# A change to a kernel

A Trainium2 kernel in raw Bass. Each change is traced through the code before it is run; then its result is given, and at the end why.

## The inputs

From the reference program:

~~~python
kernel_name = 'mk_metaformer_d1_conv_nchw256_r4_a9059a'
~~~

The reference program's inputs, by name, type and shape:

~~~text
x: float32 [32, 64, 16, 16]
L0_conv_weight: float32 [64, 1, 3, 3]
L0_conv_bias: float32 [64]
L0_conv_scl_in: float32 [64]
L0_conv_srarh_shift: float32 [64]
L0_conv_pad_fill = 0.0
L0_ffn_W_gat: float32 [64, 16]
L0_ffn_att_src: float32 [4, 4]
L0_ffn_att_dst: float32 [4, 4]
L0_ffn_b_gat: float32 [16]
L0_ffn_ln_gamma: float32 [16]
L0_ffn_ln_beta: float32 [16]
L0_ffn_W1: float32 [4, 64, 128]
L0_ffn_b1: float32 [4, 128]
L0_ffn_W2: float32 [4, 128, 64]
L0_ffn_b2: float32 [4, 64]
L0_ffn_edge_index: int32 [2, 262144]
~~~

## The kernel

This version passes the check below. Parts that the changes do not touch are left out, as marked.

~~~python
import concourse.bass as bass
from concourse import mybir
from contextlib import ExitStack
F32 = mybir.dt.float32
I32 = mybir.dt.int32
ALU = mybir.AluOpType
ACT = mybir.ActivationFunctionType
AX = mybir.AxisListType
P = 128
B, C, S = 32, 64, 256
SIDE = 16
NODES = B * S
EDGES = 262144
COLS = EDGES // P
TILES = NODES // P
HALF = B // 2
TOK = HALF * S
CH = 512
NCH = TOK // CH
PAIRS = TOK // P
HEADS, EXP = 4, 4
HE = HEADS * EXP
HID = 2 * C
SRC_BITS = 13
KEY_ONE = 0x20000000
ROW = HE + HEADS
ST = HEADS + HEADS + HE
TC = 32
PAIRW = 2 * TC
NPAIR = COLS // PAIRW
SLOTS = 4
QUADW = SLOTS * TC
NQUAD = COLS // QUADW
RAWC = PAIRW
BLK = 64
NBLK = COLS // BLK
SHARES = (COLS // 4, COLS * 3 // 8, COLS // 2, COLS // 2 + 16, COLS // 2 + 64, COLS * 9 // 16, COLS * 5 // 8,
          COLS * 3 // 4, COLS * 7 // 8, COLS)
NARROW = 3
EARLY_CHUNKS = 5
CHUNK_STAGES = 11
EARLY, MIDDLE = 4, 11
NSAMP = NBLK - 1
SROW = NSAMP + 2
FOUND_HALF = 33
SPLIT1, SPLIT2 = 16, 24
CARRY_AFTER = 24
GROUP = 8
NGROUP = TILES // GROUP + 1
def paired(tile):
    return 2 * (tile % PAIRS) + tile // PAIRS
DROPPED = 9000.0
KEY_END = 2.0 ** -55
BIG = 1.0e30
MAGIC = 12582912.0
FAR = 1 << 20
LN1_EPS, LN2_EPS, LN3_EPS = 1e-6, 1e-5, 1e-5
SLOPE = 0.2
LOG_COLS = 11
LOG_EDGES = 18
def build(nc, A, out):
    ctx = ExitStack()
    with ctx:
        def sb(name, shape, dt=F32):
            return ctx.enter_context(nc.sbuf_tensor(name, shape, dt))
        def sem(name):
            return ctx.enter_context(nc.semaphore(name))
        def dram(name, shape, dt=F32):
            return nc.dram_tensor(name, shape, dt).ap()
# ... lines 70 to 83 left out
        SP_ = SIDE + 2
# ... lines 85 to 87 left out
        LEVELS_T = list(range(LOG_COLS + 1, LOG_EDGES + 1))
        PASSES = 2 * len(LEVELS_T)
        SCALE_SLOT = PASSES - NCH // 2
        ROWS_SLOT = SCALE_SLOT - 2
        MOVES, at = [], LOG_COLS * (LOG_COLS + 1) // 2 % 2
# ... lines 93 to 97 left out
        SORTED = at
        keys = [sb("keys0", [P, COLS]), sb("keys1", [P, COLS])]
# ... lines 100 to 133 left out
        block_i = sb("block_i", [P, TILES + 1], I32)
        place = sb("place", [P, TILES + 1])
        first = sb("first", [P, TILES + 1])
        bad = vtok[:, :, :]
        empty = sb("empty", [P, TILES])
        void = sb("void", [P, TILES])
        scat_f = sb("scat_f", [P, 2, TILES])
        scat_i = sb("scat_i", [P, 2, TILES], I32)
        prev = sb("prev", [P, 1], I32)
        share = sb("share", [P, 16])
        limits = sb("limits", [P, 4, len(SHARES) - 1])
        group_i = sb("group_i", [P, NGROUP], I32)
        group_f = sb("group_f", [P, 2, NGROUP])
        border = sb("border", [P, 4])
        flags = sb("flags", [P, 4])
        pairs_f = sb("pairs_f", [1, 3])
        pairs_i = sb("pairs_i", [1, 2], I32)
        choice_i = sb("choice_i", [1, 1], I32)
        dfirst_i = sb("dfirst_i", [P, 1], I32)
        cidx_f = sb("cidx_f", [P, 1])
        cidx_i = sb("cidx_i", [P, 1], I32)
        dfirst = sb("dfirst", [P, HEADS])
        ident = sb("ident", [P, P])
        blockmean = sb("blockmean", [P, P])
        centring = sb("centring", [P, P])
        taps = sb("taps", [P, 9, P])
        gathered.append(taps[:, :, :].rearrange("p k n -> p (k n)")[:, 0:TC * ROW].rearrange("p (t r) -> p t r", r=ROW))
        hidden = [taps[:, :, :].rearrange("p k n -> p (k n)")[:, TC * ROW:TC * ROW + CH], sb("hidden1", [P, CH])[:, :]]
        ones = sb("ones", [P, P])
        halves = sb("halves", [P, 2])
        shift1 = sb("shift1", [P, P])
        shift2 = sb("shift2", [P, P])
# ... lines 166 to 182 left out
        psum = [ctx.enter_context(nc.psum_tensor(f"ps{n}", [P, 512], F32)) for n in range(8)]
        tr_ps = psum[0:4]
        ps_centre, ps_var, ps_conv, ps_h = psum[4:8]
        dests = keys[SORTED][:, :]
        onehot = [keys[1 - SORTED][:, n * GROUP * P:(n + 1) * GROUP * P] for n in range(2)]
# ... lines 188 to 191 left out
        zeros = same
        NH4 = TILES * HEADS
        nt = [keys[1][:, n * NH4:(n + 1) * NH4].rearrange("p (t h) -> p t h", h=HEADS) for n in range(8)]
        n16 = [ln2[:, n * TILES * HE:(n + 1) * TILES * HE].rearrange("p (t h e) -> p t h e", h=HEADS, e=EXP)
               for n in range(4)]
        gates = found_flat[:, 0:NH4].rearrange("p (e a h) -> p e a h", e=EXP, a=PAIRS)
        nsm = [found_flat[:, NH4 + n * TILES:NH4 + (n + 1) * TILES] for n in range(8)]
        tri, tri2 = (found_flat[:, 1024 + n * 768:1024 + (n + 1) * 768].rearrange("p (a t h) -> p a t h", a=3, h=HEADS)
                     for n in range(2))
        CHN = HEADS * (1 + EXP)
        cx = sb("cx", [P, 4, CHN])
        ct = found_flat[0:CHN, 0:12 * P].rearrange("p (a b) -> p a b", a=12)
        cback = sb("cback", [P, ST])
        names = ("edges_in x_in conv_in chan_in shifts_ready pad_in gat_in rows_in w1_in b1_in w2_in b2_in consts pool made "
                 "taps_made dve signs_ready keys_out keys_moved banks_moved ln1_centred ln1_squared ln1_var "
                 "ln1_std ln1_scale spread_ready acc_out refill_begun padded_ready conv_done x1_ready ln2_centred ln2_squared ln2_ready h_done "
                 "h_used vtok_ready vtok_std table_ready rows_out adst_out keysort_out sorted_ready counted total choice_ready "
                 "shared_in shared width width_max pairs_ready dests_ready dests_out border_ready border_moved border_used onehot "
                 "sampled sampled_used dve_after edge_step  states_out "
                 "block_ready found_in0 found_in1 dfirst_in places_ready first_ready ends_ps idx_ready "
                 "zeros_ready zeros_out heads_out neutral_ready neutral_out gath0 gath1 gath2 gath3 early_index head_in0 head_in1 "
                 "diffs_ready weights_ready state_ready state_out0 state_out1 "
                 "carry_x carry_t carry_diff carry_w carry_c carry_b carry_row carry_out carry_in carry_idx last_in0 last_in1 "
                 "hid_ps hid_ready ex_ps ex_ready node_diff node_w node_var node_std top_ready top_exp "
                 "gated out_ps final out_done").split()
        s = {n: sem(n) for n in names}
        block = ctx.enter_context(nc.Block())
        @block.sync
        def _(sp):
            for n in range(2):
                sp.dma_start(keys[n][:, :].bitcast(I32), A["edge_index"][n].rearrange("(p t) -> p t", p=P)) \
                  .then_inc(s["edges_in"], 16)
            for h in range(2):
                sp.dma_start(x_sb[h * C:(h + 1) * C, :].rearrange("p (b s) -> p b s", b=HALF),
                             A["x"][h * HALF:(h + 1) * HALF].rearrange("b c i j -> c b (i j)")) \
                  .then_inc(s["x_in"], 16)
            for h in range(2):
                rows = slice(h * C, (h + 1) * C)
# ... lines 230 to 248 left out
            sp.dma_start(b2[:, :], A["b2"].rearrange("(a e) c -> a (e c)", a=1)).then_inc(s["b2_in"], 16)
            sp.wait_ge(s["zeros_ready"], 1)
            state_rows = state_d.rearrange("(p t) h -> p (t h)", p=P).rearrange("p (a t) -> p a t", a=ST)
            for rows, n, done in ((heads_d.rearrange("(p t) h -> p (t h)", p=P).rearrange("p (a t) -> p a t", a=HEADS),
# ... lines 253 to 255 left out
                sp.dma_start(rows, zeros[:, :].rearrange("p (a t) -> p a t", a=1).broadcast_to([P, n, COLS])) \
                  .then_inc(s[done], 16)
            sp.wait_ge(s["neutral_ready"], 1)
            sp.dma_start(carry_d.rearrange("(p t) s -> p (t s)", p=P), neutral).then_inc(s["neutral_out"], 16)
            sp.wait_ge(s["table_ready"], 1)
            for h in range(2):
# ... lines 262 to 264 left out
            sp.wait_ge(s["sorted_ready"], 1)
            sp.dma_start(keys_d, keys[SORTED][:, :].bitcast(I32)).then_inc(s["keysort_out"], 16)
            keys_line = keys_d.rearrange("p t -> (p t)")
            sp.wait_ge(s["keysort_out"], 16)
            sp.wait_ge(s["choice_ready"], 1)
            choice = sp.value_load(choice_i[0:1, 0:1], min_val=0, max_val=len(SHARES) - 1)
            for n, width in enumerate(SHARES):
                with sp.If(choice == n):
                    sp.dma_start(keys[1 - SORTED][:, 0:width].bitcast(I32),
                                 keys_line[0:P * width].rearrange("(p t) -> p t", p=P)).then_inc(s["shared_in"], 16)
                    with nc.allow_non_contiguous_dma(reason="one key of each partition"):
                        sp.dma_start(prev[1:P, :], keys_line[0:(P - 1) * width]
                                     .rearrange("(p t) -> p t", p=P - 1)[:, width - 1:width]).then_inc(s["shared_in"], 16)
                with sp.Else():
                    pass
            sp.wait_ge(s["dests_ready"], 1)
            sp.dma_start(dests_d, dests).then_inc(s["dests_out"], 16)
            sp.wait_ge(s["pairs_ready"], 1)
            pairs = sp.value_load(pairs_i[0:1, 0:1], min_val=1, max_val=NPAIR)
            sp.wait_ge(s["heads_out"], 16 * TILES)
            heads_v = heads_d.rearrange("(p t) h -> p t h", p=P)
            state_v = state_d.rearrange("(p t) s -> p t s", p=P)
# ... lines 287 to 304 left out
            sp.sem_inc(s["states_out"], 1)
            sp.wait_ge(s["carry_out"], 16)
            for h in range(2):
                sp.dma_start(carried[:, h:TILES:2, :],
                             carry_d[h * NODES // 2:(h + 1) * NODES // 2].rearrange("(q p) s -> p q s", p=P)) \
                  .then_inc(s["carry_in"], 16)
            for c in range(NCH):
                sp.wait_ge(s["final"], c + 1)
# ... lines 313 to 318 left out
        def _(pool):
            steps = [0]
            def settle(ins):
                steps[0] += 1
                ins.then_inc(s["pool"], 1)
                pool.wait_ge(s["pool"], steps[0])
# ... lines 325 to 343 left out
            settle(pool.affine_select(out=shift1[:, :], in_=shift1[:, :], compare_op=ALU.not_equal, fill=1.0, base=-1,
                                      pattern=[[-1, P]], channel_multiplier=1))
            pool.tensor_tensor(centring[:, :], ident[:, :], blockmean[:, :], ALU.subtract).then_inc(s["made"], 1)
            pool.wait_ge(s["conv_in"], 32)
            pool.wait_ge(s["made"], 1)
# ... lines 349 to 351 left out
            settle(pool.memset(neutral, 0.0))
            pool.memset(neutral.rearrange("p (t s) -> p t s", s=ST)[:, :, 0:HEADS], -BIG).then_inc(s["neutral_ready"], 1)
            pool.wait_ge(s["neutral_ready"], 1)
            half_b, inv_b = half_s[:, 0:1], pow_i[:, 1:2].bitcast(F32)
            def round_down(value):
                settle(pool.tensor_scalar(qb, value, 1.0, MAGIC, ALU.mult, ALU.add))
                settle(pool.tensor_scalar(qb, qb, 1.0, -MAGIC, ALU.mult, ALU.add))
                settle(pool.tensor_tensor(qc, value, qb, ALU.subtract))
                settle(pool.tensor_scalar(qc, qc, 0.0, None, ALU.is_lt))
                settle(pool.tensor_tensor(qb, qb, qc, ALU.subtract))
            def requantise(c):
                cs = slice(c * CH, (c + 1) * CH)
                a = qa[c % 2]
                pool.wait_ge(s["acc_out"], c + 1)
                settle(pool.tensor_scalar(a, a, 32768.0, 2.0 ** -16, ALU.add, ALU.mult))
                round_down(a)
# ... lines 368 to 370 left out
                settle(pool.tensor_scalar(a, a, 32768.0, 0.0, ALU.min, ALU.max))
                round_down(a)
                settle(pool.tensor_scalar(a, qb, half_b, inv_b, ALU.add, ALU.mult))
                round_down(a)
                settle(pool.tensor_scalar(qb, qb, 255.0, -32.0, ALU.min, ALU.add))
                pool.tensor_tensor(x_sb[:, cs], x_sb[:, cs], qb, ALU.add).then_inc(s["x1_ready"], 1)
                pool.wait_ge(s["x1_ready"], c + 1)
            pool.wait_ge(s["shifts_ready"], 1)
            for c in range(NCH):
                requantise(c)
            node_bound, edge_bound, block_bound = (pool.to_reg(n - 1) for n in (NODES, EDGES, P * NBLK))
            def gather_rows(u, begin=0, end=TC):
                for t in range(begin, end):
                    pool.indirect_dma_start(out=gathered[u][:, t, :], out_offset=None, in_=rows_d,
                                            in_offset=bass.IndirectOffsetOnAxis(ap=index[u][:, t:t + 1], axis=0),
                                            bounds_check=node_bound, oob_is_err=False).then_inc(s[f"gath{u}"], 16)
            pool.wait_ge(s["rows_out"], 32)
            pool.wait_ge(s["early_index"], 1)
            gather_rows(0)
            gather_rows(1)
            pool.wait_ge(s["adst_out"], 32)
            pool.wait_ge(s["idx_ready"], 1)
            pool.indirect_dma_start(out=dfirst[:, :], out_offset=None, in_=adst_d,
                                    in_offset=bass.IndirectOffsetOnAxis(ap=dfirst_i[:, :], axis=0),
                                    bounds_check=node_bound, oob_is_err=False).then_inc(s["dfirst_in"], 16)
            gather_rows(2)
            gather_rows(3, 0, SPLIT1)
            dest_blocks = dests_d.rearrange("p (a b) -> (p a) b", b=BLK)
            pool.wait_ge(s["dests_out"], 16)
            pool.wait_ge(s["block_ready"], 1)
            pool.wait_ge(s["neutral_out"], 16)
            for t in range(TILES + 1):
                pool.indirect_dma_start(out=found[:, t, :], out_offset=None, in_=dest_blocks,
                                        in_offset=bass.IndirectOffsetOnAxis(ap=block_i[:, t:t + 1], axis=0),
                                        bounds_check=block_bound, oob_is_err=False) \
                    .then_inc(s[f"found_in{t // FOUND_HALF}"], 16)
            gather_rows(3, SPLIT1, SPLIT2)
            pool.wait_ge(s["zeros_out"], 16)
            pool.wait_ge(s["places_ready"], 1)
            for t in range(TILES):
                pool.indirect_dma_start(out=heads_d, in_=adst[:, paired(t), :], in_offset=None,
                                        out_offset=bass.IndirectOffsetOnAxis(ap=scat_i[:, 0, t:t + 1], axis=0),
                                        bounds_check=edge_bound, oob_is_err=False).then_inc(s["heads_out"], 16)
            gather_rows(3, SPLIT2, TC)
            chunks = pool.value_load(pairs_i[0:1, 1:2], min_val=1, max_val=2 * NPAIR)
            with pool.Fori(0, NQUAD - 1) as i:
                with pool.If(i * SLOTS + SLOTS < chunks):
                    for v in range(SLOTS):
                        with pool.If(i * SLOTS + (SLOTS + v) < chunks):
                            pool.wait_ge(s["state_ready"], i * SLOTS + (v + 2))
                            pool.sem_inc(s["refill_begun"], 1)
                            gather_rows(v)
                        with pool.Else():
                            pass
                with pool.Else():
                    pass
            pool.wait_ge(s["states_out"], 1)
            for t in range(TILES):
                if t == CARRY_AFTER:
                    pool.wait_ge(s["neutral_out"], 16)
                    pool.wait_ge(s["carry_row"], 1)
                    pool.indirect_dma_start(out=carry_d, in_=cback[:, :], in_offset=None,
                                            out_offset=bass.IndirectOffsetOnAxis(ap=cidx_i[:, :], axis=0),
                                            bounds_check=node_bound, oob_is_err=False).then_inc(s["carry_out"], 16)
                tile = t % 2 * PAIRS + t // 2
                pool.indirect_dma_start(out=last_rows[:, t, :], out_offset=None, in_=state_d,
                                        in_offset=bass.IndirectOffsetOnAxis(ap=scat_i[:, 1, tile:tile + 1], axis=0),
                                        bounds_check=edge_bound, oob_is_err=False).then_inc(s[f"last_in{t // PAIRS}"], 16)
        @block.tensor
        def _(pe):
            T = nc.tensor
# ... lines 442 to 458 left out
            with pe.Fori(0, NCH) as i:
# ... lines 460 to 462 left out
                pe.wait_ge(s["ln1_squared"], i + 2)
                pe.wait_ge(s["ln1_std"], i + 1)
                for j in range(CH // P):
                    last = T.matmul(ps_var[:, 2 * j:2 * j + 2], square[:, j * P:(j + 1) * P], halves[:, :],
# ... lines 467 to 471 left out
            def conv(c):
                pe.wait_ge(s["padded_ready"], c + 1)
                if c >= 1:
                    pe.wait_ge(s["acc_out"], c)
                for k in range(9):
                    last = T.matmul(ps_conv[:, :], taps[:, k, :],
                                    padded[c % 2][:, :, k // 3:k // 3 + SIDE, k % 3:k % 3 + SIDE],
                                    start=(k == 0), stop=(k == 8))
                last.then_inc(s["conv_done"], 1)
            def spread(bank, scales):
                for j in range(CH // P):
                    for h in range(2):
                        last = T.matmul(bank[h * C:(h + 1) * C, j * P:(j + 1) * P], scales(j, h).broadcast_to([P, C]),
                                        ident[:, :], start=True, stop=True)
                last.then_inc(s["spread_ready"], 1)
            def spread1(c):
                pe.wait_ge(s["ln1_scale"], 1)
                if c >= 1:
                    pe.wait_ge(s["padded_ready"], c)
                spread(ps_var, lambda j, h: std1[:, 1, c * 8 + 2 * j + h:c * 8 + 2 * j + h + 1])
            def norm2(c):
                pe.wait_ge(s["x1_ready"], c + 1)
                if c == 0:
                    pe.wait_ge(s["ln1_std"], NCH + 1)
                T.matmul(ps_centre[:, :], centring[:, :], x_sb[:, c * CH:(c + 1) * CH], start=True, stop=True) \
                    .then_inc(s["ln2_centred"], 1)
                pe.wait_ge(s["ln2_squared"], c + 1)
                if c >= 1:
                    pe.wait_ge(s["h_used"], c)
                for j in range(CH // P):
# ... lines 502 to 504 left out
                    last = T.matmul(ps_h[:, o + 2 * HE:o + 2 * HE + 2], square2[:, j * P:(j + 1) * P], halves[:, :],
                                    start=True, stop=True)
                last.then_inc(s["h_done"], 1)
            for c in range(EARLY_CHUNKS):
                spread1(c)
# ... lines 510 to 512 left out
            for n in range(PASSES):
# ... lines 514 to 528 left out
                if SCALE_SLOT - 1 <= n < PASSES - 1:
                    pe.wait_ge(s["table_ready"], 1)
                    for c in range((n - SCALE_SLOT + 1) * 2, (n - SCALE_SLOT + 1) * 2 + 2):
                        if c >= 4:
                            pe.wait_ge(s["ln2_ready"], c - 3)
                        spread(psum[4 + c % 4], lambda j, h: vtok[:, 0, 8 * c + 2 * j + h:8 * c + 2 * j + h + 1])
            pe.wait_ge(s["counted"], 1)
# ... lines 536 to 541 left out
            def experts_run(begin, end):
                for k in range(begin * EXP, end * EXP):
                    c, h, e = k // (2 * EXP), k // EXP % 2, k % EXP
                    if k >= 2:
                        pe.wait_ge(s["hid_ready"], k - 1)
                    T.matmul(psum[k % 2][:, :], w1[:, h, e, :], ln2[:, c * CH:(c + 1) * CH], start=True, stop=True) \
                        .then_inc(s["hid_ps"], 1)
                    if k >= 1:
                        expert_out(k - 1)
# ... lines 551 to 592 left out
        def _(act):
            N = nc.scalar
            act.wait_ge(s["signs_ready"], 1)
            act.sem_inc(s["ln1_squared"], 1)
            act.sem_inc(s["ln1_std"], 1)
# ... lines 598 to 604 left out
            def conv_out(c):
                act.wait_ge(s["conv_done"], c + 1)
                if c == 0:
                    act.wait_ge(s["chan_in"], 16 * 6)
                if c >= 2:
                    act.wait_ge(s["x1_ready"], c - 1)
                N.activation(qa[c % 2], ps_conv[:, :], ACT.Identity, bias=chan[:, 0:1]).then_inc(s["acc_out"], 1)
            def centre2(c):
                act.wait_ge(s["ln2_centred"], c + 1)
                N.activation(ln2[:, c * CH:(c + 1) * CH], ps_centre[:, :], ACT.Copy)
                N.activation(square2, ps_centre[:, :], ACT.Square).then_inc(s["ln2_squared"], 1)
# ... lines 616 to 677 left out
        def _(dve):
            V = nc.vector
            done = [0]
            def link(ins):
                done[0] += 1
                ins.then_inc(s["dve"], 1)
                dve.wait_ge(s["dve"], done[0])
# ... lines 685 to 732 left out
                def end(ins):
                    link(ins) if signal is None else ins.then_inc(s[signal], 1)
# ... lines 735 to 752 left out
            def norm1(c):
# ... lines 754 to 758 left out
                if c >= 2:
                    dve.wait_ge(s["conv_done"], c - 1)
                V.tensor_tensor(padded[c % 2][:, :, 1:1 + SIDE, 1:1 + SIDE],
                                centred[:, cs].rearrange("p (b r c) -> p b r c", b=2, r=SIDE),
                                ps_var[:, :].rearrange("p (b r c) -> p b r c", b=2, r=SIDE), ALU.mult) \
                 .then_inc(s["padded_ready"], 1)
                dve.wait_ge(s["padded_ready"], c + 1)
            def round_down(dst, scratch, value, scalar, op):
                link(V.tensor_scalar(scratch, value, scalar, MAGIC, op, ALU.add))
                link(V.tensor_scalar(scratch, scratch, MAGIC, None, ALU.subtract))
                link(V.scalar_tensor_tensor(out=dst, in0=value, scalar=scalar, in1=scratch, op0=op, op1=ALU.is_lt))
                link(V.tensor_tensor(dst, scratch, dst, ALU.subtract))
            def norm2(c):
                cs = slice(c * CH, (c + 1) * CH)
                dve.wait_ge(s["spread_ready"], NCH + c + 1)
                V.tensor_tensor(ln2[:, cs], ln2[:, cs], psum[4 + c % 4][:, :], ALU.mult).then_inc(s["ln2_ready"], 1)
                dve.wait_ge(s["ln2_ready"], c + 1)
            def keep_rows(c):
                dve.wait_ge(s["h_done"], c + 1)
                hp = ps_h[:, 0:CH // P * (2 * HE + 2)].rearrange("p (j n) -> p j n", n=2 * HE + 2)
                for h in range(2):
                    ts = slice(8 * c + h, 8 * c + 8, 2)
                    V.tensor_copy(table[:, ts, 0:HE], hp[:, :, h * HE:(h + 1) * HE])
                    ins = V.tensor_copy(vtok[:, 0, ts], hp[:, :, 2 * HE + h])
                ins.then_inc(s["h_used"], 1)
            def attention_terms():
# ... lines 785 to 796 left out
                V.tensor_reduce(adst[:, :, :], prod[1].rearrange("p (t h e) -> p t h e", h=HEADS, e=EXP),
                                AX.X, ALU.add).then_inc(s["table_ready"], 1)
            def move(n):
                c = EARLY_CHUNKS + n // 2
# ... lines 801 to 813 left out
            def stage_moved(n, src, dst, k, j, signal=None):
                for half in range(2):
                    last_bank = 4 if half == 1 else 3 if j == COLS // 2 else 2
                    dve.wait_ge(s["banks_moved"], 4 * n + last_bank)
                    stage(src, dst, k, j, signal, half)
            def last_stage(src, dst, k, level):
                for half in range(2):
                    stage(src, dst, k, 1, None, half)
                    hs = slice(half * COLS // 2, (half + 1) * COLS // 2)
                    V.tensor_scalar(dst[:, hs], dst[:, hs], signs[:, level - LOG_COLS:level + 1 - LOG_COLS], None, ALU.mult) \
                     .then_inc(s["keys_out"], 1)
# ... lines 825 to 853 left out
                        stage(keys[at], keys[1 - at], k, 1 << bit)
                    at = 1 - at
                assert MOVES[n][0] == at and MOVES[n][1] == 1 - at
                move(n)
                n, at = n + 1, 1 - at
                for bit in range(LOG_COLS - 1, -1, -1):
                    if bit == LOG_COLS - 1:
                        stage_moved(n - 1, keys[at], keys[1 - at], None, 1 << bit)
                    elif bit == 0 and level < LOG_EDGES:
                        last_stage(keys[at], keys[1 - at], None, level)
                    else:
                        stage(keys[at], keys[1 - at], None, 1 << bit, None if bit else "sorted_ready")
                    at = 1 - at
            assert at == SORTED
            dve.wait_ge(s["sorted_ready"], 1)
            sk = keys[at][:, :].bitcast(I32)
            other = keys[1 - at][:, :].bitcast(I32)
            link(V.tensor_scalar(keys[1 - at][:, :], keys[at][:, :], KEY_END, None, ALU.is_lt, ALU.add,
                                 accum_out=share[:, 1:2]))
            V.tensor_copy(share[:, 0:1], share[:, 1:2]).then_inc(s["counted"], 1)
            V.tensor_copy(share[:, 2:3], signs_i[:, 7:8])
            dve.wait_ge(s["total"], 1)
            link(V.tensor_copy(share[:, 3:4], ps_conv[:, 0:1]))
            V.tensor_scalar(limits[:, 3, :], limits[:, 0, :], share[:, 3:4], None, ALU.is_lt, ALU.add,
                            accum_out=share[:, 5:6])
            link(V.scalar_tensor_tensor(out=limits[:, 2, :], in0=limits[:, 0, :], scalar=share[:, 3:4], in1=limits[:, 1, :],
                                        op0=ALU.is_lt, op1=ALU.mult, accum_out=share[:, 4:5]))
            V.tensor_scalar(share[:, 7:8], share[:, 4:5], float(SHARES[0]), None, ALU.add)
            V.tensor_copy(choice_i[:, :], share[0:1, 5:6]).then_inc(s["choice_ready"], 1)
            dve.wait_ge(s["choice_ready"], 1)
            choice = dve.value_load(choice_i[0:1, 0:1], min_val=0, max_val=len(SHARES) - 1)
            width = srow[:, SROW - 1:SROW]
            own = keys[1 - at]
            def take_share(W):
                col = column[:, 0:W]
                dve.wait_ge(s["shared_in"], 16 * 2)
                own_i = own[:, 0:W].bitcast(I32)
                kept = sources[:, 0:W].bitcast(F32)
# ... lines 892 to 894 left out
                for u in range(2):
                    ins = V.tensor_scalar(index[u][:, :], own_i[:, u * TC:(u + 1) * TC], NODES - 1, None, ALU.bitwise_and)
                ins.then_inc(s["early_index"], 1)
                dve.wait_ge(s["neutral_out"], 16)
                dve.wait_ge(s["zeros_out"], 16)
                for u in range(2):
                    dve.wait_ge(s[f"state_out{u}"], 16)
# ... lines 902 to 906 left out
                link(V.tensor_tensor(kept[:, RAWC:W], own[:, RAWC:W], own[:, RAWC - 1:W - 1], ALU.not_equal))
                link(V.tensor_tensor(kept[:, RAWC:W], kept[:, RAWC:W], real[:, RAWC:W], ALU.mult))
                link(V.tensor_tensor_scan(times[:, 0:W], ones[:, 0:1].broadcast_to([P, W]), kept, 0.0, ALU.mult, ALU.add))
                V.tensor_copy(srow[:, SROW - 1:SROW], times[:, W - 1:W]).then_inc(s["width"], 1)
                link(V.scalar_tensor_tensor(out=real, in0=col, scalar=1.0, in1=times[:, 0:W], op0=ALU.add, op1=ALU.subtract))
                link(V.tensor_tensor(far[0], real, kept, ALU.mult))
                f = 0
                for b in range(LOG_COLS):
                    k = 1 << b
                    link(V.tensor_scalar(moves, far[f], k, None, ALU.bitwise_and))
                    V.copy_predicated(own_i[:, 0:W - k], moves[:, k:W], own_i[:, k:W])
                    link(V.scalar_tensor_tensor(out=far[1 - f], in0=moves, scalar=0.0, in1=far[f], op0=ALU.is_equal, op1=ALU.mult))
                    link(V.copy_predicated(far[1 - f][:, 0:W - k], moves[:, k:W], far[f][:, k:W]))
                    f = 1 - f
                dve.wait_ge(s["width_max"], 1)
                link(V.tensor_reduce(pairs_f[:, 2:3], ps_conv[0:1, 128:256], AX.X, ALU.max))
                for n, w in enumerate((PAIRW, TC)):
                    pf = pairs_f[:, n:n + 1]
                    link(V.tensor_scalar(pf, pairs_f[:, 2:3], float(w - 1), 1.0 / w, ALU.add, ALU.mult))
                    link(V.tensor_scalar(pf, pf, (1.0 / w - 1.0) / 2.0, MAGIC, ALU.add, ALU.add))
                    link(V.tensor_scalar(pf, pf, MAGIC, float((1, SLOTS)[n]), ALU.subtract, ALU.max))
                V.tensor_copy(pairs_i[:, :], pairs_f[:, 0:2]).then_inc(s["pairs_ready"], 1)
                within, behind_v = far[1 - f].bitcast(F32), moves.bitcast(F32)
                link(V.tensor_scalar(sources[:, 0:W], own_i, NODES - 1, None, ALU.bitwise_and))
                if W < COLS:
                    V.memset(sources[:, W:COLS], 0)
                    V.memset(times[:, W:COLS], 0.0)
                    V.memset(same[:, W:COLS], 1.0)
                    V.memset(dests[:, W:COLS], DROPPED)
                for u in range(2, SLOTS):
                    V.tensor_copy(index[u][:, :], sources[:, u * TC:(u + 1) * TC])
                V.tensor_scalar(own_i, own_i, SRC_BITS, (1 << (SRC_BITS + 2)) - 1, ALU.logical_shift_right, ALU.bitwise_and)
                link(V.tensor_scalar(within, col, width, None, ALU.is_lt))
                V.scalar_tensor_tensor(out=real, in0=far[f], scalar=share[:, 8:9], in1=col, op0=ALU.subtract, op1=ALU.add)
                link(V.tensor_scalar(behind_v, within, -DROPPED, DROPPED, ALU.mult, ALU.add))
                link(V.tensor_tensor(real, real, within, ALU.mult))
                V.tensor_tensor(times[:, 0:W - 1], real[:, 1:W], real[:, 0:W - 1], ALU.subtract)
                V.tensor_scalar(times[:, W - 1:W], real[:, W - 1:W], -1.0, None, ALU.mult)
                V.tensor_tensor(dests[:, 0:W], own_i, behind_v, ALU.max).then_inc(s["dests_ready"], 1)
                dve.wait_ge(s["dests_ready"], 1)
                V.tensor_scalar(dfirst_i[:, :], dests[:, 0:1], float(NODES - 1), None, ALU.min).then_inc(s["idx_ready"], 1)
                V.tensor_scalar(srow[:, 0:NSAMP], dests.rearrange("p (a b) -> p a b", b=BLK)[:, 1:NBLK, 0], 0.0, None, ALU.add)
                V.tensor_scalar(srow[:, NSAMP:NSAMP + 1], share[:, 2:3], float(COLS), None, ALU.mult)
# ... lines 950 to 956 left out
                link(V.tensor_tensor(flags[:, 0:1], flags[:, 0:1], share[:, 9:10], ALU.mult))
                V.tensor_copy(border[:, 0:1], flags[:, 0:1]).then_inc(s["border_ready"], 1)
                link(V.tensor_tensor(same[:, 1:W], dests[:, 1:W], dests[:, 0:W - 1], ALU.is_equal))
                V.memset(same[:, 0:1], 1.0)
# ... lines 961 to 965 left out
            with dve.Else():
                done[0] = begun
                take_share(COLS)
            dve.wait_ge(s["border_moved"], 1)
            V.tensor_copy(flags[:, 2:3], ps_conv[:, 0:1])
            V.tensor_tensor(flags[:, 1:2], border[:, 3:4], ps_conv[:, 1:2], ALU.is_equal)
# ... lines 972 to 982 left out
            ins = V.tensor_tensor(group_f[:, 1, :], share[:, 11:12].broadcast_to([P, NGROUP]), group_f[:, 1, :], ALU.subtract)
            ins.then_inc(s["border_used"], 1)
            dve.wait_ge(s["border_used"], 1)
            above = found_flat[:, 0:GROUP * P]
            def count_samples(c):
                tiles = GROUP if c < NGROUP - 1 else 1
                ts = slice(c * GROUP, c * GROUP + tiles)
                dve.wait_ge(s["sampled"], c + 1)
                ps = psum[4 + c % 4][:, 0:tiles * SROW].rearrange("p (t n) -> p t n", n=SROW)
                cmp = found_flat[:, 2048:2048 + tiles * NSAMP].rearrange("p (t n) -> p t n", n=NSAMP)
                V.tensor_copy(found_row[:, 0, ts], ps[:, :, NSAMP])
                V.tensor_copy(found_row[:, 1, ts], ps[:, :, NSAMP + 1])
                V.tensor_tensor(cmp, ps[:, :, 0:NSAMP],
                                targets[:, ts].rearrange("p (t a) -> p t a", a=1).broadcast_to([P, tiles, NSAMP]),
                                ALU.is_lt).then_inc(s["sampled_used"], 1)
                dve.wait_ge(s["sampled_used"], c + 1)
                link(V.tensor_reduce(block_f[:, ts], cmp, AX.X, ALU.add))
            for c in range(NGROUP):
                n = GROUP * P if c < NGROUP - 1 else P
                if c >= 2:
                    dve.wait_ge(s["sampled"], c - 1)
                link(V.tensor_scalar(above[:, 0:n], nodes1k[:, 0:n], group_f[:, 1, c:c + 1], None, ALU.is_gt))
                V.scalar_tensor_tensor(out=onehot[c % 2][:, 0:n], in0=nodes1k[:, 0:n], scalar=group_f[:, 0, c:c + 1],
                                       in1=above[:, 0:n], op0=ALU.is_gt, op1=ALU.subtract).then_inc(s["onehot"], 1)
                dve.wait_ge(s["onehot"], c + 1)
                if c >= 1:
                    count_samples(c - 1)
# ... lines 1010 to 1029 left out
            link(V.tensor_tensor(bad[:, 1, :], place[:, 0:TILES], found_row[:, 1, 0:TILES], ALU.is_equal))
            link(V.tensor_tensor(bad[:, 0, :], bad[:, 0, :], bad[:, 1, :], ALU.max))
            V.scalar_tensor_tensor(out=scat_f[:, 0, :], in0=bad[:, 0, :], scalar=float(FAR), in1=first[:, 0:TILES],
                                   op0=ALU.mult, op1=ALU.add)
            link(V.tensor_scalar(scat_f[:, 1, :], end, -1.0, 0.0, ALU.add, ALU.max))
            V.tensor_copy(scat_i[:, :, :], scat_f[:, :, :]).then_inc(s["places_ready"], 1)
            dve.wait_ge(s["dfirst_in"], 16)
            V.tensor_copy(adst_e[1][:, :, TC - 1], dfirst[:, :])
            V.memset(top_e[1][:, :, TC:TC + 1], 0.0)
            V.memset(state[1][:, TC - 1, HEADS:ST], 0.0)
            link(V.memset(state[1][:, TC - 1, 0:HEADS], -BIG))
            dve.sem_inc(s["state_ready"], 1)
            STEPS = 8
            pairs = dve.value_load(pairs_i[0:1, 0:1], min_val=1, max_val=NPAIR)
            chunks = dve.value_load(pairs_i[0:1, 1:2], min_val=1, max_val=2 * NPAIR)
            def edge_chunk(i, v):
                u, w = v % 2, v // 2
                off = i * QUADW + v * TC
                step = [0]
                def after(ins):
                    step[0] += 1
                    ins.then_inc(s["edge_step"], 1)
                    dve.wait_ge(s["edge_step"], i * (SLOTS * STEPS) + (v * STEPS + step[0]))
                g, st, last = gathered[v], state[u], 1 - u
                ad, top = adst_e[u], top_e[u]
                sm, mult = same[:, bass.ds(off, TC)], times[:, bass.ds(off, TC)]
                def by_head(row):
                    return row.rearrange("p (a t) -> p a t", a=1).broadcast_to([P, HEADS, TC])
                dve.wait_ge(s[f"gath{v}"], i * (16 * TC) + 16 * TC)
                dve.wait_ge(s[f"head_in{u}"], i * 32 + (w * 16 + 16))
                dve.wait_ge(s[f"state_out{u}"], i * 32 + (w * 16 + 16))
                dve.wait_ge(s["state_ready"], i * SLOTS + (v + 1))
                V.tensor_scalar(fresh, sm, -1.0, BIG, ALU.add, ALU.mult)
                after(V.tensor_scalar(behind, mult, 0.0, -BIG, ALU.is_equal, ALU.mult))
                after(V.tensor_tensor(masked, g[:, :, HE:ROW].rearrange("p t h -> p h t"), by_head(behind), ALU.add))
                for h in range(HEADS):
                    V.tensor_tensor_scan(st[:, :, h], fresh, masked[:, h, :], state[last][:, TC - 1, h:h + 1],
                                         ALU.add, ALU.max)
                    ins = V.tensor_tensor_scan(ad[:, h, :], sm, headrow[u][:, :, h], adst_e[last][:, h, TC - 1:TC],
                                               ALU.mult, ALU.add)
                V.tensor_copy(top[:, :, 0:1], top_e[last][:, :, TC:TC + 1])
                V.tensor_copy(index[v][:, :], sources[:, bass.ds(off + QUADW, TC)])
                after(ins)
                V.tensor_tensor(raw[:, 0], masked, ad, ALU.add)
                after(V.tensor_tensor(raw[:, 1], st[:, :, 0:HEADS].rearrange("p t h -> p h t"), ad, ALU.add))
                V.scalar_tensor_tensor(out=raw[:, 0], in0=raw[:, 0], scalar=SLOPE, in1=raw[:, 0], op0=ALU.mult, op1=ALU.max)
                after(V.scalar_tensor_tensor(out=top[:, :, 1:TC + 1], in0=raw[:, 1], scalar=SLOPE, in1=raw[:, 1],
                                             op0=ALU.mult, op1=ALU.max))
                V.tensor_tensor(diff[:, 0], raw[:, 0], top[:, :, 1:TC + 1], ALU.subtract)
                after(V.tensor_tensor(diff[:, 1], top[:, :, 0:TC], top[:, :, 1:TC + 1], ALU.subtract))
                V.tensor_scalar(diff[:, 1], diff[:, 1], 0.0, None, ALU.min).then_inc(s["diffs_ready"], 1)
                dve.wait_ge(s["weights_ready"], i * SLOTS + (v + 1))
                V.tensor_tensor(diff[:, 0], weight[:, 1], by_head(sm), ALU.mult)
                after(V.tensor_tensor(raw[:, 0], weight[:, 0], by_head(mult), ALU.mult))
                for h in range(HEADS):
                    ins = V.tensor_tensor(part[:, h], g[:, :, h * EXP:(h + 1) * EXP].rearrange("p t e -> p e t"),
                                          raw[:, 0, h:h + 1, :].broadcast_to([P, EXP, TC]), ALU.mult)
                after(ins)
                for h in range(HEADS):
                    c = HEADS + h
                    V.tensor_tensor_scan(st[:, :, c], diff[:, 0, h], raw[:, 0, h], state[last][:, TC - 1, c:c + 1],
                                         ALU.mult, ALU.add)
                    for e in range(EXP):
                        c = 2 * HEADS + h * EXP + e
                        ins = V.tensor_tensor_scan(st[:, :, c], diff[:, 0, h], part[:, h, e],
                                                   state[last][:, TC - 1, c:c + 1], ALU.mult, ALU.add)
                ins.then_inc(s["state_ready"], 1)
                assert step[0] == STEPS
            with dve.Fori(0, NQUAD) as i:
                for w in range(2):
                    with dve.If(i * 2 + w < pairs):
# ... lines 1101 to 1103 left out
                        with dve.Else():
                            dve.wait_ge(s["state_out1"], i * 32 + (w * 16 + 16))
                            dve.wait_ge(s["state_ready"], i * SLOTS + (w * 2 + 2))
                            V.tensor_copy(adst_e[1][:, :, TC - 1], adst_e[0][:, :, TC - 1])
                            V.tensor_copy(state[1][:, TC - 1, :], state[0][:, TC - 1, :]).then_inc(s["state_ready"], 1)
# ... lines 1109 to 1117 left out
            link(V.tensor_tensor(cidx_f[:, :], flags[:, 0:1], flags[:, 1:2], ALU.mult))
            V.tensor_copy(cx[:, 3, :], cidx_f[:, 0:1].broadcast_to([P, CHN])).then_inc(s["carry_x"], 1)
            dve.wait_ge(s["carry_t"], 1)
            link(V.tensor_copy(ct[:, 0:4, :], ps_centre[0:CHN, :].rearrange("p (a b) -> p a b", a=4)))
            M_, V_, D_, C_ = (ct[:, n, :] for n in range(4))
# ... lines 1123 to 1130 left out
            link(V.tensor_tensor(ct[:, 5, 1:P], ct[:, 9, 0:P - 1], ct[:, 9, 1:P], ALU.subtract))
            V.tensor_scalar(ct[:, 5, :], ct[:, 5, :], 0.0, None, ALU.min).then_inc(s["carry_diff"], 1)
            dve.wait_ge(s["carry_w"], 1)
            V.tensor_tensor(ct[:, 7, :], ct[:, 7, :], C_, ALU.mult)
            link(V.tensor_tensor(ct[:, 6, :], ct[:, 6, :], V_, ALU.mult))
# ... lines 1136 to 1138 left out
            V.tensor_copy(ct[:, 10, 1:P], ct[:, 8, 0:P - 1])
            V.tensor_copy(ct[:, 11, 1:P], ct[:, 9, 0:P - 1]).then_inc(s["carry_c"], 1)
            dve.wait_ge(s["carry_b"], 1)
            bm = ps_var[:, 0:CHN].rearrange("p (h k) -> p h k", h=HEADS)
            bv = ps_var[:, 32:32 + CHN].rearrange("p (h k) -> p h k", h=HEADS)
            V.tensor_copy(cback[:, 0:HEADS].rearrange("p (h a) -> p h a", a=1), bm[:, :, 0:1])
            V.tensor_copy(cback[:, HEADS:2 * HEADS].rearrange("p (h a) -> p h a", a=1), bv[:, :, 0:1])
            V.tensor_copy(cback[:, 2 * HEADS:ST].rearrange("p (h e) -> p h e", h=HEADS), bv[:, :, 1:1 + EXP]) \
             .then_inc(s["carry_row"], 1)
            def nodes(k):
                ts = slice(k * PAIRS, (k + 1) * PAIRS)
# ... lines 1150 to 1152 left out
                dve.wait_ge(s[f"last_in{k}"], 16 * PAIRS)
                dve.wait_ge(s["carry_in"], 32)
                ec = void[:, ts].rearrange("p (t a) -> p t a", a=1).broadcast_to([P, PAIRS, HEADS])
                link(V.tensor_tensor(nt_[0], last[:, :, 0:HEADS], ec, ALU.add))
# ... lines 1157 to 1168 left out
                def spread(x):
                    return x.rearrange("p t (h a) -> p t h a", a=1).broadcast_to([P, PAIRS, HEADS, EXP])
# ... lines 1171 to 1183 left out
                def per_row(n):
                    return rowc[:, n:n + 1, :].broadcast_to([P, PAIRS, HE])
                def per_node(x):
                    return x.rearrange("p (t a) -> p t a", a=1).broadcast_to([P, PAIRS, HE])
# ... lines 1188 to 1209 left out
                def per_four(x):
                    return x.rearrange("p (t a) -> p t a", a=1).broadcast_to([P, PAIRS, EXP])
# ... lines 1212 to 1218 left out
            def finish(c):
                dve.wait_ge(s["out_ps"], c + 1)
                cs = slice(c * CH, (c + 1) * CH)
                V.tensor_tensor(x_sb[:, cs], x_sb[:, cs], psum[c % 2][:, :], ALU.add).then_inc(s["final"], 1)
# ... lines 1223 to 1236 left out
def kernel(**inputs):
# ... lines 1238 to 1242 left out
    for name, value in inputs.items():
# ... lines 1244 to 1251 left out
        args[short] = nc.dram_tensor("in_" + short, a.shape, mybir.dt.from_np(a.dtype), kind="ExternalInput").ap()
    out = nc.dram_tensor("out", (B, C, SIDE, SIDE), F32, kind="ExternalOutput").ap()
# ... lines 1254 to 1256 left out
~~~

## The check

Each version is built for the chip and then run in the instruction-level simulator with its race detector on. The run must end, and the outputs must be finite and agree with the reference within bounds. A version can fail by a data race, a semaphore race, a deadlock, NaN or inf, wrong values, a read of memory that it has not written, or a refusal by the build. The simulator fills memory that was never written with NaN and refuses most reads of bytes that still belong to an earlier tile.

## Change 1, to the kernel above

~~~diff
--- before.py
+++ after.py
@@ -146,8 +146,8 @@
         group_f = sb("group_f", [P, 2, NGROUP])
         border = sb("border", [P, 4])
         flags = sb("flags", [P, 4])
-        pairs_f = sb("pairs_f", [1, 3])
-        pairs_i = sb("pairs_i", [1, 2], I32)
+        pairs_f = sb("pairs_f", [1, 4])
+        pairs_i = sb("pairs_i", [1, 3], I32)
         choice_i = sb("choice_i", [1, 1], I32)
         dfirst_i = sb("dfirst_i", [P, 1], I32)
         cidx_f = sb("cidx_f", [P, 1])
@@ -204,14 +204,14 @@
         cback = sb("cback", [P, ST])
         names = ("edges_in x_in conv_in chan_in shifts_ready pad_in gat_in rows_in w1_in b1_in w2_in b2_in consts pool made "
                  "taps_made dve signs_ready keys_out keys_moved banks_moved ln1_centred ln1_squared ln1_var "
-                 "ln1_std ln1_scale spread_ready acc_out refill_begun padded_ready conv_done x1_ready ln2_centred ln2_squared ln2_ready h_done "
+                 "ln1_std ln1_scale spread_ready acc_out refill_begun rows_taken padded_ready conv_done x1_ready ln2_centred ln2_squared ln2_ready h_done "
                  "h_used vtok_ready vtok_std table_ready rows_out adst_out keysort_out sorted_ready counted total choice_ready "
-                 "shared_in shared width width_max pairs_ready dests_ready dests_out border_ready border_moved border_used onehot "
-                 "sampled sampled_used dve_after edge_step  states_out "
+                 "shared_in width width_max pairs_ready dests_ready dests_out border_ready border_moved border_used onehot "
+                 "sampled sampled_used edge_step  states_out "
                  "block_ready found_in0 found_in1 dfirst_in places_ready first_ready ends_ps idx_ready "
-                 "zeros_ready zeros_out heads_out neutral_ready neutral_out gath0 gath1 gath2 gath3 early_index head_in0 head_in1 "
+                 "zeros_ready zeros_out heads_out neutral_ready neutral_out gath0 gath1 gath2 gath3 rest0 rest1 rest2 rest3 early_index head_in0 head_in1 "
                  "diffs_ready weights_ready state_ready state_out0 state_out1 "
-                 "carry_x carry_t carry_diff carry_w carry_c carry_b carry_row carry_out carry_in carry_idx last_in0 last_in1 "
+                 "carry_x carry_t carry_diff carry_w carry_c carry_b carry_row carry_out carry_in last_in0 last_in1 "
                  "hid_ps hid_ready ex_ps ex_ready node_diff node_w node_var node_std top_ready top_exp "
                  "gated out_ps final out_done").split()
         s = {n: sem(n) for n in names}
@@ -383,7 +383,8 @@
                 for t in range(begin, end):
                     pool.indirect_dma_start(out=gathered[u][:, t, :], out_offset=None, in_=rows_d,
                                             in_offset=bass.IndirectOffsetOnAxis(ap=index[u][:, t:t + 1], axis=0),
-                                            bounds_check=node_bound, oob_is_err=False).then_inc(s[f"gath{u}"], 16)
+                                            bounds_check=node_bound, oob_is_err=False) \
+                        .then_inc(s[f"{'gath' if t < TC // 2 else 'rest'}{u}"], 16)
             pool.wait_ge(s["rows_out"], 32)
             pool.wait_ge(s["early_index"], 1)
             gather_rows(0)
@@ -413,13 +414,18 @@
                                         bounds_check=edge_bound, oob_is_err=False).then_inc(s["heads_out"], 16)
             gather_rows(3, SPLIT2, TC)
             chunks = pool.value_load(pairs_i[0:1, 1:2], min_val=1, max_val=2 * NPAIR)
+            half_chunks = pool.value_load(pairs_i[0:1, 2:3], min_val=1, max_val=4 * NPAIR)
             with pool.Fori(0, NQUAD - 1) as i:
                 with pool.If(i * SLOTS + SLOTS < chunks):
                     for v in range(SLOTS):
                         with pool.If(i * SLOTS + (SLOTS + v) < chunks):
                             pool.wait_ge(s["state_ready"], i * SLOTS + (v + 2))
                             pool.sem_inc(s["refill_begun"], 1)
-                            gather_rows(v)
+                            gather_rows(v, 0, TC // 2)
+                            with pool.If(i * (2 * SLOTS) + (2 * SLOTS + 2 * v + 1) < half_chunks):
+                                gather_rows(v, TC // 2, TC)
+                            with pool.Else():
+                                pass
                         with pool.Else():
                             pass
                 with pool.Else():
@@ -866,8 +872,6 @@
                     at = 1 - at
             assert at == SORTED
             dve.wait_ge(s["sorted_ready"], 1)
-            sk = keys[at][:, :].bitcast(I32)
-            other = keys[1 - at][:, :].bitcast(I32)
             link(V.tensor_scalar(keys[1 - at][:, :], keys[at][:, :], KEY_END, None, ALU.is_lt, ALU.add,
                                  accum_out=share[:, 1:2]))
             V.tensor_copy(share[:, 0:1], share[:, 1:2]).then_inc(s["counted"], 1)
@@ -919,13 +923,13 @@
                     link(V.copy_predicated(far[1 - f][:, 0:W - k], moves[:, k:W], far[f][:, k:W]))
                     f = 1 - f
                 dve.wait_ge(s["width_max"], 1)
-                link(V.tensor_reduce(pairs_f[:, 2:3], ps_conv[0:1, 128:256], AX.X, ALU.max))
-                for n, w in enumerate((PAIRW, TC)):
+                link(V.tensor_reduce(pairs_f[:, 3:4], ps_conv[0:1, 128:256], AX.X, ALU.max))
+                for n, w in enumerate((PAIRW, TC, TC // 2)):
                     pf = pairs_f[:, n:n + 1]
-                    link(V.tensor_scalar(pf, pairs_f[:, 2:3], float(w - 1), 1.0 / w, ALU.add, ALU.mult))
+                    link(V.tensor_scalar(pf, pairs_f[:, 3:4], float(w - 1), 1.0 / w, ALU.add, ALU.mult))
                     link(V.tensor_scalar(pf, pf, (1.0 / w - 1.0) / 2.0, MAGIC, ALU.add, ALU.add))
-                    link(V.tensor_scalar(pf, pf, MAGIC, float((1, SLOTS)[n]), ALU.subtract, ALU.max))
-                V.tensor_copy(pairs_i[:, :], pairs_f[:, 0:2]).then_inc(s["pairs_ready"], 1)
+                    link(V.tensor_scalar(pf, pf, MAGIC, float((1, SLOTS, 2 * SLOTS)[n]), ALU.subtract, ALU.max))
+                V.tensor_copy(pairs_i[:, :], pairs_f[:, 0:3]).then_inc(s["pairs_ready"], 1)
                 within, behind_v = far[1 - f].bitcast(F32), moves.bitcast(F32)
                 link(V.tensor_scalar(sources[:, 0:W], own_i, NODES - 1, None, ALU.bitwise_and))
                 if W < COLS:
@@ -1042,6 +1046,7 @@
             STEPS = 8
             pairs = dve.value_load(pairs_i[0:1, 0:1], min_val=1, max_val=NPAIR)
             chunks = dve.value_load(pairs_i[0:1, 1:2], min_val=1, max_val=2 * NPAIR)
+            half_chunks = dve.value_load(pairs_i[0:1, 2:3], min_val=1, max_val=4 * NPAIR)
             def edge_chunk(i, v):
                 u, w = v % 2, v // 2
                 off = i * QUADW + v * TC
@@ -1055,7 +1060,12 @@
                 sm, mult = same[:, bass.ds(off, TC)], times[:, bass.ds(off, TC)]
                 def by_head(row):
                     return row.rearrange("p (a t) -> p a t", a=1).broadcast_to([P, HEADS, TC])
-                dve.wait_ge(s[f"gath{v}"], i * (16 * TC) + 16 * TC)
+                dve.wait_ge(s[f"gath{v}"], i * (8 * TC) + 8 * TC)
+                with dve.If(i * (2 * SLOTS) + (2 * v + 1) < half_chunks):
+                    dve.wait_ge(s[f"rest{v}"], i * (8 * TC) + 8 * TC)
+                    dve.sem_inc(s["rows_taken"], 1)
+                with dve.Else():
+                    pass
                 dve.wait_ge(s[f"head_in{u}"], i * 32 + (w * 16 + 16))
                 dve.wait_ge(s[f"state_out{u}"], i * 32 + (w * 16 + 16))
                 dve.wait_ge(s["state_ready"], i * SLOTS + (v + 1))
~~~

### Trace

**Step 1. The hunks, in order.**
1. `pairs_f` grows from [1,3] to [1,4], and `pairs_i` from [1,2] to [1,3].
2. Semaphore names: `rows_taken` and `rest0..rest3` are added; `shared`, `dve_after` and `carry_idx` are dropped.
3. `gather_rows` signals `gath{u}` for t < 16 and `rest{u}` for t >= 16.
4. Pool loads `half_chunks` and splits each refill, with the second half under a nested If.
5. The bindings `sk` and `other` are removed.
6. In `take_share` the maximum moves to column 3, a third count (w = 16) is made, and three columns are copied to `pairs_i`.
7. DVE loads `half_chunks`.
8. `edge_chunk` waits on half of `gath{v}`, and conditionally on `rest{v}`.

**Step 2. Space and names.** Each partition gains 8 bytes of SBUF, before padding. The semaphore list grows by two and holds roughly 110 names; the Trainium skill gives 256 per core. No printed line uses `s["shared"]`, `s["dve_after"]` or `s["carry_idx"]`; `shared_in` is a separate name and stays. `sk` and `other` appear in no printed line. Uses in the left-out parts of `take_share` and elsewhere cannot be checked.

**Step 3. Is the new count right?** For w = 16 the chain computes (x + 15)/16 - 15/32 + MAGIC. With x + 15 = 16q + r the remainder term lies in -15/32..15/32, so rounding gives q = ceil(x/16). x = 1 gives 16/16 - 0.469 = 0.531, hence 1; x = 16 gives 31/16 - 0.469 = 1.469, hence 1; x = 17 gives 2 - 0.469 = 1.531, hence 2. Subtracting MAGIC and taking the max with `2 * SLOTS` gives at least 8. At x = 2048 it is 128, equal to `4 * NPAIR` with NPAIR = 32. The `value_load` bounds hold.

**Step 4. Is the source maximum overwritten?** The old loop over n = 0, 1 left column 2 alone. The new loop writes columns 0, 1, 2 and reads column 3, which only the reduce writes. Each instruction is linked, so the same-engine read-after-write has its semaphore wait. The copy of `pairs_f[:, 0:3]` into `pairs_i[:, :]` has shape [1,3] on both sides.

**Step 5. Do the added links upset `done`?** Three more `link` calls are traced for each width, since the loop does not depend on W. Branches restart at `done[0] = begun`, and each grows by 3 equally, so the totals after the branches still agree with one another. The selecting lines are left out, but the increment is uniform.

**Step 6. Who orders the new loads of `pairs_i`?** DVE waits for `dests_ready` and much later `places_ready`, both after the `pairs_i` copy on its own queue. Pool reaches its loads only after `dests_out` >= 16, which SP issues after `dests_ready`, and after `places_ready`. Column 2 is written by the same instruction as column 1. The ordering that covers `chunks` covers `half_chunks`.

**Step 7. Initial gathers.** Slots 0, 1 and 2 run t = 0..31: 16 DMAs on `gath`, 16 on `rest`, so 256 each. Slot 3 runs 0..15 on `gath3` = 256, then 16..23 on `rest3` = 128, then 24..31 for 256. DVE at i = 0 waits for `8 * TC` = 256 on `gath{v}`. Its condition 2v + 1 < half_chunks has left side 1, 3, 5, 7 against at least 8, so it is always true, and it waits for 256 on `rest{v}`. Could one partial total satisfy the wait? 256 is the full sum of all increments so far, and the skill's warning about 16 engines finishing separately is met.

**Step 8. Do the two conditions match later?** Pool at trip i tests 8i + 8 + 2v + 1; DVE consumes that refill at trip i + 1 and tests 8(i + 1) + 2v + 1. These are the same number. First refill, v = 0: both test 9. Middle, DVE trip 8, v = 2: 69, and Pool trip 7: 56 + 8 + 5 = 69. Last, DVE trip 15, v = 3: 127, and Pool trip 14: 127; with half_chunks = 128 it is taken. The wait value is then 4096, the result of 16 fills of 256. No DVE wait lacks its increments.

**Step 9. Can a skipped half be followed by another use of that semaphore?** A skip means half_chunks <= 8i + 2v + 1, so width <= 16(8i + 2v + 1) and chunks <= 4i + v + 1. Chunk 4i + v is then the last real one. No later `rest{v}` count is off by the skipped 256.

**Step 10. Can refill DMAs race with readers of `gathered[v]` or `index[v]`?** Pool waits for `state_ready` >= 4i + v + 2 before both halves. The DVE increment giving that value ends chunk (i, v), whose reads of `g` all precede it through `after` waits. The nested If comes later on Pool's own queue. DVE rewrites `index[v]` only after the `gath{v}` and `rest{v}` waits, so all 32 index readers are finished; with a skip, no second-half reader was issued. The early-next-increment hazard is closed too, as Pool issues the next fill only after DVE has passed both waits.

**Step 11. What does the skipped half read?** `g[:, 16:32]` is read in the last chunk with no new gather. Is it unwritten? The i = 0 gathers fill it unconditionally and DVE waited for them, as Step 7 shows, so it holds finite rows of an earlier quad. An access racing a DMA is absent, as none is in flight there.

**Step 12. Do stale rows change values?** Skipped columns are at or past the maximum width, so `within` is 0 on every partition and `real` is 0. `times[k] = real[k+1] - real[k]` is 0 there; columns past W are memset to 0. Then `behind` = -BIG, and adding an ordinary attention term to -1e30 in fp32 leaves -1e30 whatever the row. `raw[:, 0]` = weight * mult = 0, and `part` = stale finite value * 0 = 0. The scans receive the same additions as with any other row. `sm` and `ad` come from `same` and `headrow`, which are untouched.

**Step 13. Control flow and `rows_taken`.** DVE increments `rows_taken` after the conditional wait; no printed line waits on it, and it reaches at most 64. Each If has its Else immediately. No `after` lies inside the new branch, so `step[0] == STEPS` stays 8. Both engines keep one more loaded value; the Trainium skill does not say how many registers remain. A wait on `gath{v}` in left-out lines would matter, since its totals halved, but none is printed.

**Step 14. Weighing.** No fault follows from the printed lines. The riskiest new access is DVE's read of `gathered[v][:, 16:32]` in the last chunk without a fresh `rest{v}` wait. It is closed by `float((1, SLOTS, 2 * SLOTS)[n])`, which forces the first fill and its wait, and by `times` = 0, which masks the stale rows. Remaining doubt lies in unseen uses of dropped names and in register pressure. The forecast is a pass.

Verdict before the run: it passes the check (chance of passing: 87 in 100).

### Result

The version passed the check.

## Why change 1 passed

A near version failed with a semaphore race:

~~~text
SemaphoreRace: DVE (I-5520) waits for semaphore $177 gath0 >= 768, which can be met by Pool (I-1039) (incremented it to 528), Pool (I-1040) (incremented it to 544), Pool (I-1041) (incremented it to 560), Pool (I-1042) (incremented it to 576), Pool (I-1043) (incremented it to 592), Pool (I-1044) (incremented it to 608), Pool (I-1045) (incremented it to 624), Pool (I-1046) (incremented it to 640), Pool (I-1047) (incremented it to 656), Pool (I-1048) (incremented it to 672), Pool (I-1049) (incremented it to 688), Pool (I-1050) (incremented it to 704), Pool (I-1051) (incremented it to 720), Pool (I-1052) (incremented it to 736), Pool (I-1053) (incremented it to 752), Pool (I-1054) (incremented i [cut]
~~~

From that version to this one:

~~~diff
--- before.py
+++ after.py
@@ -207,10 +207,10 @@
                  "ln1_std ln1_scale spread_ready acc_out refill_begun rows_taken padded_ready conv_done x1_ready ln2_centred ln2_squared ln2_ready h_done "
                  "h_used vtok_ready vtok_std table_ready rows_out adst_out keysort_out sorted_ready counted total choice_ready "
-                 "shared_in shared width width_max pairs_ready dests_ready dests_out border_ready border_moved border_used onehot "
-                 "sampled sampled_used dve_after edge_step  states_out "
+                 "shared_in width width_max pairs_ready dests_ready dests_out border_ready border_moved border_used onehot "
+                 "sampled sampled_used edge_step  states_out "
                  "block_ready found_in0 found_in1 dfirst_in places_ready first_ready ends_ps idx_ready "
-                 "zeros_ready zeros_out heads_out neutral_ready neutral_out gath0 gath1 gath2 gath3 early_index head_in0 head_in1 "
+                 "zeros_ready zeros_out heads_out neutral_ready neutral_out gath0 gath1 gath2 gath3 rest0 rest1 rest2 rest3 early_index head_in0 head_in1 "
                  "diffs_ready weights_ready state_ready state_out0 state_out1 "
-                 "carry_x carry_t carry_diff carry_w carry_c carry_b carry_row carry_out carry_in carry_idx last_in0 last_in1 "
+                 "carry_x carry_t carry_diff carry_w carry_c carry_b carry_row carry_out carry_in last_in0 last_in1 "
                  "hid_ps hid_ready ex_ps ex_ready node_diff node_w node_var node_std top_ready top_exp "
                  "gated out_ps final out_done").split()
@@ -384,5 +384,6 @@
                     pool.indirect_dma_start(out=gathered[u][:, t, :], out_offset=None, in_=rows_d,
                                             in_offset=bass.IndirectOffsetOnAxis(ap=index[u][:, t:t + 1], axis=0),
-                                            bounds_check=node_bound, oob_is_err=False).then_inc(s[f"gath{u}"], 16)
+                                            bounds_check=node_bound, oob_is_err=False) \
+                        .then_inc(s[f"{'gath' if t < TC // 2 else 'rest'}{u}"], 16)
             pool.wait_ge(s["rows_out"], 32)
             pool.wait_ge(s["early_index"], 1)
@@ -1060,7 +1061,7 @@
                 def by_head(row):
                     return row.rearrange("p (a t) -> p a t", a=1).broadcast_to([P, HEADS, TC])
-                dve.wait_ge(s[f"gath{v}"], i * (16 * TC) + 8 * TC)
+                dve.wait_ge(s[f"gath{v}"], i * (8 * TC) + 8 * TC)
                 with dve.If(i * (2 * SLOTS) + (2 * v + 1) < half_chunks):
-                    dve.wait_ge(s[f"gath{v}"], i * (16 * TC) + 16 * TC)
+                    dve.wait_ge(s[f"rest{v}"], i * (8 * TC) + 8 * TC)
                     dve.sem_inc(s["rows_taken"], 1)
                 with dve.Else():
~~~

The riskiest point is `edge_chunk` starting after half a refill. DVE waits for `gath{v}` at `i * (8 * TC) + 8 * TC`, and that semaphore is now raised only by gathers with t below 16, so at i = 1 the wait value 512 is the full sum of two sets of 16 gathers times 16. The other half goes to `rest{v}`, waited for at its own full sum. No increment of another half can fill the count. `state_ready` keeps Pool from starting the next refill early.

In the near version all 32 gathers of a refill raised one semaphore, and DVE waited for `i * (16 * TC) + 8 * TC`. At i = 1 that is 768, the number in the message, while the refill raises `gath0` from 512 up to 1024. Gathers are not ordered on completion, so any 16 of the 32 could meet it; the message lists Pool increments such as 528 to 752 and is then cut. The rule is the DMA skill page's: only the full count tells that the data landed, and DMAs in flight sharing a semaphore can fill each other's count. The kernel before the change waited only for the full `i * (16 * TC) + 16 * TC`.

On a chip. No chip run of this version is shown, and a pass in the simulator leaves that open.

The trace in hindsight. The forecast was right. Steps 7 and 10 decided it: each wait equals the full sum of its own semaphore, and `state_ready` holds back the next fill. Step 8 showed that both engines test the same number.

Step 6 is false where it says "DVE waits for `dests_ready` and much later `places_ready`": in the printed lines DVE increments `places_ready` and Pool waits for it. Its conclusion stands, because the `pairs_i` copy comes earlier on DVE's queue than the compute instructions that raise `dests_ready`, for which DVE waits before its loads, and `places_ready`, for which Pool waits before its own. Step 14 is false where it says that `float((1, SLOTS, 2 * SLOTS)[n])` forces the first fill: the gathers before Pool's loop are unconditional, as Step 11 says, and the floor forces only DVE's wait for `rest{v}` at i = 0.

Step 12 leans on left-out lines for finite `weight` and for `ps_conv` holding the widths. The pass settles, for the build and simulator, the doubts about dropped names and the extra loaded values.

To carry over. When a wait on a DMA semaphore is moved to part of a batch, check that the wait equals the full sum of that part's increments and all earlier ones, and that every other increment of the semaphore is ordered after the wait or after the increments that it counts. Where the other part is conditional, check that issuer and waiter test the same number.
